# A change to a kernel

A Trainium2 kernel in raw Bass. Each change is traced through the code before it is run; then its result is given, and at the end why.

## The inputs

From the reference program:

~~~python
kernel_name = 'mk_prb_d1_jaxref_r4_7a048c'
~~~

The reference program's inputs, by name, type and shape:

~~~text
L0_attn_x: float32 [16, 512, 256]
L0_attn_w_down_q: float32 [128, 256]
L0_attn_w_down_kv: float32 [128, 256]
L0_attn_w_up_q: float32 [1024, 128]
L0_attn_w_up_k: float32 [1024, 128]
L0_attn_w_up_v: float32 [1024, 128]
L0_attn_w_out: float32 [256, 1024]
L0_attn_ln_scale: float32 [256]
L0_attn_ln_bias: float32 [256]
L0_ffn_centroids: float32 [8, 256]
L0_ffn_ln_g: float32 [256]
L0_ffn_ln_b: float32 [256]
L0_ffn_w1: float32 [8, 256, 1024]
L0_ffn_b1: float32 [8, 1024]
L0_ffn_w2: float32 [8, 1024, 256]
L0_ffn_b2: float32 [8, 256]
~~~

## The kernel

This version passes the check below. Parts that the changes do not touch are left out, as marked.

~~~python
from contextlib import ExitStack
import numpy as np
import concourse.bass as bass
from concourse import mybir
F32 = mybir.dt.float32
F32R = mybir.dt.float32r
I32 = mybir.dt.int32
ACT = mybir.ActivationFunctionType
ALU = mybir.AluOpType
AX = mybir.AxisListType
RADD = bass.bass_isa.ReduceOp.add
P = 128
S = 512
D = 256
KD = D // P
H = 16
DH = 64
L = 128
PAIRS = H // 2
TQ = S // P
E = 8
FF = 1024
NF = FF // P
EPS = 1e-5
SCALE = 1.0 / 8.0
BIG = -3.0e38
SHIFTS = [28, 25, 22, 19, 16, 13, 10, 7, 4, 1, 0]
CANDS = 7
MROWS = 2 * TQ
def layer_norm_stage(nc, t, a, B):
    sem = {}
    with ExitStack() as c:
        def sb(name, shape, dt=F32):
            return c.enter_context(nc.sbuf_tensor(name, shape, dt))
        for n in (*(f"{w}{k}" for w in ("x_loaded", "stored") for k in range(4)), "stats_ready", "aggr_ready", "rows_ready", "z_ready", "base_ready",
                  "zt_full", "norm_ready", "score_full", "score_copied", "tile_full", "tile_copied", "pool_step", "passed"):
            sem[n] = c.enter_context(nc.semaphore("ln_" + n))
        GB = min(4, B)
        x = sb("ln_x", [P, GB, TQ, D])
        st = sb("ln_stats", [P, GB, TQ, 6])
        mv = sb("ln_mv", [P, GB, TQ, 2])
        tmp = sb("ln_tmp", [P, 8, GB, TQ])
        rows = sb("ln_rows", [P, 3, GB, TQ])
        zb = sb("ln_zb", [P, GB, TQ, 2 * D])
        normT = sb("ln_normT", [P, 2, KD, S])
        scoreT = sb("ln_scoreT", [E, 2, S])
        ps_z = c.enter_context(nc.psum_tensor("ln_ps_z", [P, 2, KD, S], F32))
        ps_s = c.enter_context(nc.psum_tensor("ln_ps_s", [E, 2, S], F32))
        ps_t = c.enter_context(nc.psum_tensor("ln_ps_t", [P, 2, S], F32))
        raw = {n: sb("raw_" + n, s) for n, s in
               (("wq", [P, 2, H * DH]), ("wk", [P, 2, H * DH]), ("wv", [P, H * DH]), ("wd", [P, KD, 2, L]))}
        loads = [
            (raw["wq"][:], a["wq"]), (raw["wk"][:], a["wk"]), (raw["wv"][:], a["wv"]),
            (raw["wd"][:, :, 0], a["wdqT"].rearrange("(k p) l -> p k l", p=P)),
            (raw["wd"][:, :, 1], a["wdkvT"].rearrange("(k p) l -> p k l", p=P)),
            (t["wo"][:], a["woT"].rearrange("(h p) d -> p h d", p=P)),
            (t["cos"][:], a["cos"]), (t["sin"][:], a["sin"]), (t["own"][:], a["own_tile"]),
            (t["gb"][:, 0], a["attn_g"]), (t["gb"][:, 1], a["attn_b"]),
        ]
        weights_loaded, weights_rounded, weights_split = [
            c.enter_context(nc.semaphore("weights_" + n)) for n in ("loaded", "rounded", "split")]
        block = c.enter_context(nc.Block())
        ROWS0, SLOT0 = GB, 2
        @block.sync
        def _(sp):
            with sp.Fori(0, B // GB) as i:
                for k in range(GB):
                    sp.wait_ge(sem["base_ready"], GB * i + k + 1)
                    sp.wait_ge(sem["z_ready"], GB * i + k + 1)
                    sp.dma_start(x[:, k], t["x"][GB * i + k].rearrange("(t p) d -> p t d", p=P)).then_inc(sem[f"x_loaded{k}"], 16)
                for k in range(GB):
                    sp.wait_ge(sem["z_ready"], GB * i + k + 1 + ROWS0)
                    sp.wait_ge(sem["base_ready"], GB * i + k + 1 + ROWS0)
                    sp.dma_start(t["rows_by_seq"][GB * i + k], zb[:, k]).then_inc(sem[f"stored{k}"], 16)
            for k in range(GB):
                sp.wait_ge(sem[f"stored{k}"], 16 * (B // GB) + 16)
        @block.vector
        def _(dve):
            with dve.Fori(0, B // GB) as i:
                for k in range(GB):
                    dve.wait_ge(sem[f"x_loaded{k}"], 16 * i + 16)
                    for q in range(TQ):
                        last = nc.vector.bn_stats(st[:, k, q], x[:, k, q])
                last.then_inc(sem["stats_ready"], 1)
                dve.wait_ge(sem["stats_ready"], i + 1)
                dve.sem_inc(sem["passed"], 1)
                for k in range(GB):
                    for q in range(TQ):
                        last = nc.vector.bn_aggr(mv[:, k, q], st[:, k, q])
                last.then_inc(sem["aggr_ready"], 1)
                dve.wait_ge(sem["rows_ready"], i + 1)
                for k in range(GB):
                    dve.wait_ge(sem[f"stored{k}"], 16 * i + 16)
                    for q in range(TQ):
                        last = nc.vector.tensor_scalar(zb[:, k, q, 0:D], x[:, k, q], mv[:, k, q, 0:1],
                                                       rows[:, 0, k, q:q + 1], ALU.subtract, ALU.mult)
                    last.then_inc(sem["z_ready"], 1)
                for k in range(GB + 1):
                    if k < GB:
                        dve.wait_ge(sem["score_full"], GB * i + k + 1 + SLOT0)
                        nc.vector.tensor_copy(scoreT[:, k % 2], ps_s[:, k % 2]).then_inc(sem["score_copied"], 1)
                    if k:
                        j = k - 1
                        dve.wait_ge(sem["tile_full"], GB * i + j + 1)
                        nc.vector.tensor_copy(
                            t["scores"][:, :, bass.ds((GB * i + j) * TQ, TQ)],
                            ps_t[:, j % 2, 0:TQ * E].rearrange("p (t e) -> p e t", e=E)).then_inc(sem["tile_copied"], 1)
            dve.wait_ge(weights_loaded, 16 * len(loads))
            names = ("wq", "wk", "wv", "wd")
            for name in names:
                nc.vector.tensor_copy(t[name][:, 0], raw[name][:]).then_inc(weights_rounded, 1)
            for n, name in enumerate(names):
                dve.wait_ge(weights_rounded, n + 1)
                nc.vector.tensor_tensor(t[name][:, 1], raw[name][:], t[name][:, 0].bitcast(F32), ALU.subtract).then_inc(weights_split, 1)
        @block.gpsimd
        def _(pool):
            nc.gpsimd.memset(tmp[:, 7], -0.5).then_inc(sem["pool_step"], 1)
            pool.sem_inc(sem["base_ready"], ROWS0)
            pool.sem_inc(sem["z_ready"], ROWS0)
            for k in range(GB):
                pool.sem_inc(sem[f"stored{k}"], 16)
            with pool.Fori(0, B // GB) as i:
                pool.wait_ge(sem["aggr_ready"], i + 1)
                mean = mv[:, :, :, 0]
                var = mv[:, :, :, 1]
                steps = [
                    lambda: nc.gpsimd.tensor_scalar(tmp[:, 0], var, EPS, None, ALU.add),
                    lambda: nc.gpsimd.tensor_tensor(tmp[:, 1], tmp[:, 0], tmp[:, 7], ALU.pow),
                    lambda: nc.gpsimd.tensor_tensor(tmp[:, 2], var, tmp[:, 1], ALU.mult),
                    lambda: nc.gpsimd.tensor_tensor(tmp[:, 3], tmp[:, 2], tmp[:, 1], ALU.mult),
                    lambda: nc.gpsimd.tensor_scalar(tmp[:, 4], tmp[:, 3], EPS, None, ALU.add),
                    lambda: nc.gpsimd.tensor_tensor(tmp[:, 5], tmp[:, 4], tmp[:, 7], ALU.pow),
                    lambda: nc.gpsimd.tensor_tensor(rows[:, 0], tmp[:, 5], tmp[:, 1], ALU.mult),
                    lambda: nc.gpsimd.tensor_scalar(rows[:, 1], tmp[:, 1], 2.0, 1.0, ALU.mult, ALU.add),
                    lambda: nc.gpsimd.tensor_tensor(tmp[:, 6], mean, tmp[:, 1], ALU.mult),
                ]
                for j, step in enumerate(steps):
                    pool.wait_ge(sem["pool_step"], 9 * i + j + 1)
                    pool.sem_inc(sem["passed"], 1)
                    step().then_inc(sem["pool_step"], 1)
                pool.wait_ge(sem["pool_step"], 9 * i + 10)
                pool.sem_inc(sem["passed"], 1)
                nc.gpsimd.tensor_scalar(rows[:, 2], tmp[:, 6], -2.0, None, ALU.mult).then_inc(sem["rows_ready"], 1)
        @block.scalar
        def _(act):
            for dst, src in loads:
                act.dma_start(dst, src).then_inc(weights_loaded, 16)
            with act.Fori(0, B // GB) as i:
                act.wait_ge(sem["rows_ready"], i + 1)
                for j in range(GB + 1):
                    if j < GB:
                        act.wait_ge(sem[f"stored{j}"], 16 * i + 16)
                        for q in range(TQ):
                            last = nc.scalar.activation(zb[:, j, q, D:2 * D], x[:, j, q], ACT.Identity,
                                                        bias=rows[:, 2, j, q:q + 1], scale=rows[:, 1, j, q:q + 1])
                        last.then_inc(sem["base_ready"], 1)
                    if j:
                        k = j - 1
                        act.wait_ge(sem["zt_full"], GB * i + k + 1)
                        act.wait_ge(sem["score_full"], GB * i + k + 1)
                        for kd in range(KD):
                            last = nc.scalar.activation(normT[:, k % 2, kd], ps_z[:, k % 2, kd], ACT.Identity,
                                                        bias=t["ffn_b"][:, kd:kd + 1], scale=t["ffn_g"][:, kd:kd + 1])
                        last.then_inc(sem["norm_ready"], 1)
        @block.tensor
        def _(pe):
            for name in ("norm_ready", "score_copied", "tile_copied", "score_full"):
                pe.sem_inc(sem[name], SLOT0)
            with pe.Fori(0, B // GB) as i:
                for j in range(GB + 2):
                    if j < GB:
                        n = GB * i + j
                        pe.wait_ge(sem["z_ready"], n + 1 + ROWS0)
                        pe.wait_ge(sem["norm_ready"], n + 1)
                        for kd in range(KD):
                            for q in range(TQ):
                                last = nc.tensor.transpose(ps_z[:, j % 2, kd, q * P:(q + 1) * P],
                                                           zb[:, j, q, kd * P:(kd + 1) * P], t["ident"][:])
                        last.then_inc(sem["zt_full"], 1)
                    if 0 <= j - 1 < GB:
                        k = j - 1
                        n = GB * i + k
                        pe.wait_ge(sem["norm_ready"], n + 1 + SLOT0)
                        pe.wait_ge(sem["score_copied"], n + 1)
                        for kd in range(KD):
                            last = nc.tensor.matmul(ps_s[:, k % 2], t["centT"][:, kd], normT[:, k % 2, kd],
                                                    start=(kd == 0), stop=(kd == KD - 1))
                        last.then_inc(sem["score_full"], 1)
                    if 0 <= j - 2 < GB:
                        k = j - 2
                        n = GB * i + k
                        pe.wait_ge(sem["score_copied"], n + 1 + SLOT0)
                        pe.wait_ge(sem["tile_copied"], n + 1)
                        pe.sem_inc(sem["passed"], 1)
                        for q in range(TQ):
                            last = nc.tensor.transpose(ps_t[:, k % 2, q * E:(q + 1) * E],
                                                       scoreT[:, k % 2, q * P:(q + 1) * P], t["ident"][0:E, 0:E])
                        last.then_inc(sem["tile_full"], 1)
def attention_stage(nc, t, a, B):
    R = F32R
    NT = B * S // P
    C = B * S // E
    assert B == 2 * E
    with ExitStack() as c:
        def sb(name, shape, dt=F32):
            return c.enter_context(nc.sbuf_tensor("at_" + name, shape, dt))
        def sem(name):
            return c.enter_context(nc.semaphore("at_" + name))
        wq, wk, wv, wd, wo, cos, sin, own, gb = [t[n] for n in ("wq", "wk", "wv", "wd", "wo", "cos", "sin", "own", "gb")]
        zr = sb("zr", [P, TQ, D])
        h32 = sb("h32", [P, 2, S])
        hs = sb("hs", [P, 2, KD, S], R)
        cl = sb("cl", [P, 2, 2, S], R)
        V = sb("V", [P, TQ, H * DH])
        rot = sb("rot", [P, 4, S])
        qr = sb("qr", [P, S])
        kr = sb("kr", [P, S])
        kA = sb("kA", [P, 2, 2, S], R)
        kB = sb("kB", [P, 2, 2, S], R)
        qC = sb("qC", [P, 2, 2, S], R)
        qD = sb("qD", [P, 2, 2, S], R)
        mx = sb("mx", [P, MROWS])
        probs = sb("probs", [P, 2, TQ, 2, S])
        psum_k = sb("psum_k", [P, 2, S])
        den_t = sb("den_t", [P, S])
        rec_col = sb("rec_col", [P, S // 32])
        rec = sb("rec", [P, S])
        oT = sb("oT", [P, PAIRS, S])
        v = sb("rt_v", [P, NT])
        avail = sb("rt_avail", [P, NT])
        pen = sb("rt_pen", [P, NT])
        w = sb("rt_work", [P, 10, NT])
        ge = sb("rt_ge", [P, CANDS, NT])
        cand = sb("rt_cand", [P, CANDS], I32)
        cur = sb("rt_cur", [P, 2], I32)
        step = sb("rt_step", [P, 1], I32)
        cnt = sb("rt_cnt", [P, CANDS])
        tot = sb("rt_tot", [P, CANDS])
        flags = sb("rt_flags", [P, CANDS])
        one = sb("rt_one", [P, 8])
        nrem = sb("rt_nrem", [P, 2])
        pos = sb("rt_pos", [P, NT])
        posi = sb("rt_posi", [P, NT], I32)
        ring = [c.enter_context(nc.psum_tensor(f"at_ring{i}", [P, 2, S], F32)) for i in range(2)]
        mb = c.enter_context(nc.psum_tensor("at_maxima", [P, 2, S], F32))
        po = c.enter_context(nc.psum_tensor("at_out", [P, S], F32))
        xb = c.enter_context(nc.psum_tensor("at_mixed", [P, S], F32))
        ring_full, ring_read = sem("ring_full"), sem("ring_read")
        x_full, x_read = sem("x_full"), sem("x_read")
        m_full, m_read = sem("m_full"), sem("m_read")
        mt_full, m_rows = sem("mt_full"), sem("m_rows")
        pv_full, o_done = sem("pv_full"), sem("o_done")
        out_full, out_done = sem("out_full"), sem("out_done")
        qr_ready, kr_ready = sem("qr_ready"), sem("kr_ready")
        hi_ready, kb_ready = sem("hi_ready"), sem("kb_ready")
        alo_ready, qlo_ready = sem("alo_ready"), sem("qlo_ready")
        summed = sem("summed")
        rec_step = sem("rec_step")
        h32_ready, hhi_ready, hlo_ready = sem("h32_ready"), sem("hhi_ready"), sem("hlo_ready")
        c32_ready, chi_ready, clo_ready = sem("c32_ready"), sem("chi_ready"), sem("clo_ready")
        z_loaded, res_loaded, res_stored, reload = sem("z_loaded"), sem("res_loaded"), sem("res_stored"), sem("reload")
        rt_step, rt_asked, rt_count, rt_total, rt_list, rt_rows, rt_scattered = [
            sem("rt_" + n) for n in ("step", "asked", "count", "total", "list", "rows", "scattered")]
        start = sem("start")
        PV0, SUM0, O0, OUT0, STORED0 = 2, 6, 1, 1, 16
        PER_SEQ = TQ + PAIRS * TQ + 2
        def ring_local(b, kind, p=0, kt=0):
            last = isinstance(b, int) and b == B - 1
            if kind == "V":
                return kt
            if kind == "z":
                return TQ + 5 * TQ
            if kind == "c":
                return TQ + 6 * TQ + 1
            return TQ + TQ * p + kt + (0 if last else (p >= 5) + (p >= 6))
        def ring_at(b, kind, p=0, kt=0):
            return 2 + PER_SEQ * b + ring_local(b, kind, p, kt)
        def x_order(kind):
            order = []
            for p in range(PAIRS):
                order += [("den", p - 1)] if p else []
                order += [(w, p + 2) for w in ("qA", "qB", "kA", "kB")] if p + 2 < PAIRS or kind != "odd_last" else []
                order += [("list", j) for j in range(2) if LIST_AT.get((kind, j)) == p]
            return order + [("den", PAIRS - 1)]
        LIST_AT = {("odd", 0): 4, ("odd", 1): 5, ("even_last", 1): 0}
        KINDS = ("even", "odd", "even_last", "odd_last")
        X = {kind: {u: n for n, u in enumerate(x_order(kind))} for kind in KINDS}
        X_EVEN, X_ODD, X_EVEN_LAST = [len(X[kind]) for kind in KINDS[:3]]
        def x_uses(i, odd, last):
            before = 8 + (X_EVEN + X_ODD) * i + ((X_EVEN_LAST if last else X_EVEN) if odd else 0)
            return before, ("odd" if odd else "even") + ("_last" if last else "")
        def x_at(xs, use):
            return xs[0] + X[xs[1]][use]
        ROUNDS = len(SHIFTS)
        SUMS = ROUNDS + 2
        assert SUMS - 1 == PAIRS + LIST_AT["odd", 0]
        def each_pair(engine, body):
            with engine.Fori(0, E - 1) as i:
                body(i, 0, False)
                body(i, 1, False)
            body(E - 1, 0, True)
            body(E - 1, 1, True)
        WHAT = {"qA": (wq, 0, 0), "qB": (wq, 1, 0), "kA": (wk, 0, 1), "kB": (wk, 1, 1)}
        block = c.enter_context(nc.Block())
        @block.sync
        def _(sp):
            def load_z(b):
                sp.dma_start(zr[:], t["rows_by_seq"][b][:, :, 0:D]).then_inc(z_loaded, 16)
            def body(i, odd, last_two):
                b, last = 2 * i + odd, last_two and odd == 1
                if not last:
                    sp.wait_ge(res_stored, 16 * b + STORED0)
                    sp.sem_inc(reload, 1)
                    load_z(b + 1)
                    sp.wait_ge(ring_full, ring_at(b, "z") + 1)
                else:
                    sp.wait_ge(res_stored, 16 * b + STORED0)
                sp.sem_inc(reload, 1)
                sp.dma_start(zr[:], t["rows_by_seq"][b][:, :, D:2 * D]).then_inc(res_loaded, 16)
                sp.wait_ge(out_done, b + 1 + OUT0)
                sp.dma_start(t["rows_by_seq"][b][:, :, D:2 * D], zr[:]).then_inc(res_stored, 16)
            load_z(0)
            sp.wait_ge(ring_full, 1)
            sp.sem_inc(res_stored, STORED0)
            each_pair(sp, body)
            sp.wait_ge(res_stored, 16 * B + STORED0)
        @block.tensor
        def _(pe):
            T = nc.tensor
            def mm3(dst, w, x, first, last):
                T.matmul(dst, w[0], x[0], start=first, stop=False)
                T.matmul(dst, w[0], x[1], start=False, stop=False)
                return T.matmul(dst, w[1], x[0], start=False, stop=last)
            def ring_slot(n, local):
                if not (isinstance(n, int) and n < 2):
                    pe.wait_ge(ring_read, n - 1)
                return ring[local % 2]
            def transpose_z(b, n):
                pe.wait_ge(z_loaded, 16 * b + 16)
                slot = ring_slot(n, 0)
                for kd in range(KD):
                    for q in range(TQ):
                        last = T.transpose(slot[:, kd, q * P:(q + 1) * P], zr[:, q, kd * P:(kd + 1) * P], t["ident"][:])
                last.then_inc(ring_full, 1)
            def latents(b, n):
                pe.wait_ge(hlo_ready, b + 1)
                pe.wait_ge(hhi_ready, b + 1)
                slot = ring_slot(n, 1)
                for w in range(2):
                    for kd in range(KD):
                        last = mm3(slot[:, w], [wd[:, i, kd, w] for i in range(2)], [hs[:, i, kd] for i in range(2)],
                                   kd == 0, kd == KD - 1)
                last.then_inc(ring_full, 1)
            def values(b):
                for kt in range(TQ):
                    slot = ring_slot(ring_at(b, "V", 0, kt), kt)
                    for n in range(2):
                        last = mm3(slot[:, n], [cl[:, i, 1, kt * P:(kt + 1) * P] for i in range(2)],
                                   [wv[:, i, n * S:(n + 1) * S] for i in range(2)], True, True)
                    last.then_inc(ring_full, 1)
            def project(n, what, p, seq):
                if n is not None:
                    pe.wait_ge(x_read, n)
                if p % PAIRS == 0 and what == "qA":
                    pe.wait_ge(clo_ready, seq + 1)
                    pe.wait_ge(chi_ready, seq + 1)
                w, swap, which = WHAT[what]
                cols = slice((p % PAIRS) * P, (p % PAIRS + 1) * P)
                mm3(xb[:], [w[:, i, swap, cols] for i in range(2)], [cl[:, i, which] for i in range(2)],
                    True, True).then_inc(x_full, 1)
            def maxima(g, p, j, b=None):
                par, head = p % 2, j // 2
                if not (isinstance(g, int) and g == 0 and j == 0):
# ... lines 374 to 380 left out
                for i in range(2):
                    q = 2 * (j % 2) + i
                    last = T.matmul(mb[:, i], qC[:, par, head, q * P:(q + 1) * P], kA[:, par, head], start=True, stop=True)
                last.then_inc(m_full, 1)
            def maxima_rows(g):
                pe.wait_ge(m_read, 4 * g + 4)
                T.transpose(mb[0:MROWS, 0, 0:P], mx[:], t["ident"][:]).then_inc(mt_full, 1)
            def scores(b, g, p, kt):
# ... lines 389 to 396 left out
                for head in range(2):
                    T.matmul(slot[:, head], kA[:, par, head, keys], qC[:, par, head], start=True, stop=False)
                    last = T.matmul(slot[:, head], kB[0:DH + MROWS, par, head, keys], qD[0:DH + MROWS, par, head],
                                    start=False, stop=True)
                last.then_inc(ring_full, 1)
            def times_v(b, g, p, kt):
# ... lines 403 to 411 left out
            def denominators(xs, g, p):
                pe.wait_ge(x_read, x_at(xs, ("den", p)))
                pe.wait_ge(summed, 3 * g + 3 + SUM0)
                for head in range(2):
                    last = T.matmul(xb[head * DH:(head + 1) * DH], t["ones"][:, 0:DH], psum_k[:, head], start=True, stop=True)
                last.then_inc(x_full, 1)
            def earlier(xs, e, j):
                pe.wait_ge(x_read, x_at(xs, ("list", j)))
                pe.wait_ge(rt_list, 2 * e + (1 if xs[1] == "even_last" else j + 1))
                T.matmul(xb[:, 0:NT], t["before"][:], w[:, 8 + j], start=True, stop=True)
                T.matmul(xb[:, NT:2 * NT], t["ones"][:], w[:, 8 + j], start=True, stop=True).then_inc(x_full, 1)
            def out_pair(b, p):
                pe.wait_ge(o_done, PAIRS * b + p + 1 + O0)
                for q in range(TQ):
                    last = T.matmul(mb[:, q // 2, (q % 2) * D:(q % 2 + 1) * D], oT[:, p, q * P:(q + 1) * P], wo[:, p],
                                    start=(p == 0 and q % 2 == 0), stop=(p == PAIRS - 1), skip_group_check=True)
                if p == PAIRS - 1:
                    last.then_inc(out_full, 1)
            def body(i, odd, last_two):
                b, last = 2 * i + odd, last_two and odd == 1
                xs = x_uses(i, odd, last_two)
                values(b)
                for p in range(PAIRS):
                    g = PAIRS * b + p
                    prev = (b, g - 1, p - 1)
                    ahead = not last or p + 2 < PAIRS
                    nxt = not last or p + 1 < PAIRS
                    def proj(what):
                        if ahead:
                            project(x_at(xs, (what, p + 2)), what, p + 2, b + (p + 2) // PAIRS)
                    def mxs(j):
                        if nxt:
                            maxima(g + 1, p + 1, j, b)
                    if p:
                        times_v(*prev, 0)
                        times_v(*prev, 1)
                    scores(b, g, p, 0)
                    scores(b, g, p, 1)
                    if p:
                        denominators(xs, g - 1, p - 1)
                    mxs(0)
                    proj("qA")
                    if p:
                        times_v(*prev, 2)
                    mxs(1)
                    proj("qB")
                    scores(b, g, p, 2)
                    mxs(2)
                    proj("kA")
                    if p:
                        times_v(*prev, 3)
                    mxs(3)
                    scores(b, g, p, 3)
                    proj("kB")
                    if nxt:
                        maxima_rows(g + 1)
                    if p == 4 and not last:
                        transpose_z(b + 1, ring_at(b, "z"))
                    if p == 5 and not last:
                        latents(b + 1, ring_at(b, "c"))
                    for j in range(2):
                        if LIST_AT.get((xs[1], j)) == p:
                            earlier(xs, i, j)
                g = PAIRS * b + PAIRS - 1
                pe.wait_ge(m_rows, g + 1 if last else g + 2)
                for p in range(PAIRS - 2):
                    out_pair(b, p)
                for kt in range(TQ):
                    times_v(b, g, PAIRS - 1, kt)
                denominators(xs, g, PAIRS - 1)
                for p in (PAIRS - 2, PAIRS - 1):
                    out_pair(b, p)
# ... lines 484 to 491 left out
            maxima_rows(0)
            each_pair(pe, body)
        @block.scalar
        def _(act):
            A = nc.scalar
# ... lines 497 to 530 left out
            def rounded_k(p):
                par = p % 2
                for head in range(2):
                    last = A.copy(kB[0:DH, par, head], kr[head * DH:(head + 1) * DH])
                last.then_inc(kb_ready, 1)
            def exps(b, g, p, kt):
# ... lines 537 to 541 left out
                A.activation(probs[:, p % 2, kt], ring[ring_local(b, "S", p, kt) % 2][:], ACT.Exp, scale=SCALE).then_inc(ring_read, 1)
            def body(i, odd, last_two):
                b, last = 2 * i + odd, last_two and odd == 1
                xs = x_uses(i, odd, last_two)
                for kt in range(TQ):
                    n = ring_at(b, "V", 0, kt)
                    act.wait_ge(ring_full, n + 1)
                    if kt == 0:
                        act.wait_ge(pv_full, PAIRS * b + PV0)
                    A.copy(V[:, kt].rearrange("p (n s) -> p n s", n=2), ring[kt % 2][:]).then_inc(ring_read, 1)
                for p in range(PAIRS):
                    g = PAIRS * b + p
                    nxt = not last or p + 1 < PAIRS
                    done = ring_at(b, "V") if p == 0 else ring_at(b, "S", p - 1, TQ - 1) + 1
                    if nxt:
                        rounded(g + 1, p + 1, 0, done)
                    exps(b, g, p, 0)
                    if nxt:
                        rounded(g + 1, p + 1, 1, None)
                    exps(b, g, p, 1)
                    if nxt:
                        rounded_k(p + 1)
                    exps(b, g, p, 2)
                    exps(b, g, p, 3)
                    if p == 4 and not last:
                        normed(b + 1, ring_at(b, "z"))
                    if p == 5 and not last:
                        latent(b + 1, ring_at(b, "c"), x_at(xs, ("kB", PAIRS - 1)) + 1)
# ... lines 570 to 574 left out
            rounded_k(0)
            each_pair(act, body)
        @block.vector
        def _(dve):
            V_ = nc.vector
            steps, first_step = [0], [0]
            neg, K, thr = one[:, 0:1], one[:, 1:2], cur[:, 0:1]
            def link(ins):
                ins.then_inc(rt_step, 1)
                steps[0] += 1
                dve.wait_ge(rt_step, first_step[0] + steps[0])
            def route_sign(e):
                s = t["scores"][:, bass.ds(e, 1), :].rearrange("p o t -> p (o t)")
                link(V_.tensor_tensor(v[:], s, avail[:], ALU.mult))
                link(V_.tensor_tensor(v[:], v[:], pen[:], ALU.add))
                link(V_.tensor_scalar(w[:, 0], v[:], 0.0, None, ALU.is_ge, ALU.add, accum_out=cnt[:, 0:1]))
                dve.sem_inc(rt_count, 1)
# ... lines 592 to 643 left out
            def route_place(xs):
                prefix(xs, 1)
                link(V_.tensor_scalar(w[:, 5], w[:, 5], nrem[:, 1:2], None, ALU.add))
                link(V_.tensor_tensor(w[:, 5], w[:, 5], w[:, 9], ALU.mult))
                link(V_.tensor_tensor(pos[:], pos[:], w[:, 5], ALU.add))
            def route_remove():
                link(V_.tensor_tensor(avail[:], avail[:], w[:, 9], ALU.subtract))
                link(V_.tensor_scalar(pen[:], avail[:], -BIG, BIG, ALU.mult, ALU.add))
                link(V_.tensor_scalar(nrem[:, 0:1], nrem[:, 0:1], -float(C), None, ALU.add))
                link(V_.tensor_scalar(nrem[:, 1:2], nrem[:, 1:2], float(C), None, ALU.add))
            STEPS = 3 + 9 + 6 * ROUNDS + 8 + 1 + 3 + 3 + 3 + 3 + 4
# ... lines 655 to 682 left out
            def k_rest(g, p, head):
                par, s = p % 2, slice(head * DH, (head + 1) * DH)
                o = slice((1 - head) * DH, (2 - head) * DH)
                dve.wait_ge(hi_ready, 2 * g + head + 1)
                V_.tensor_tensor(kA[o, par, head], kr[s], kA[s, par, head].bitcast(F32), ALU.subtract).then_inc(alo_ready, 1)
            def q_rest(g, p):
                V_.tensor_tensor(qD[0:DH, p % 2, 1], qr[DH:P], qC[DH:P, p % 2, 1].bitcast(F32), ALU.subtract).then_inc(qlo_ready, 1)
            def reduce(g, j):
                dve.wait_ge(m_full, 4 * g + j + 1)
                V_.tensor_reduce(mx[:, 2 * j:2 * j + 2], mb[:], AX.X, ALU.max, negate=True).then_inc(m_read, 1)
            def rotate(n, what, g):
                dve.wait_ge(x_full, n + 1)
# ... lines 695 to 697 left out
                V_.tensor_tensor(rot[:, (0 if q else 2) + (what[1] == "B")], xb[:], (sin if what[1] == "B" else cos)[:],
                                 ALU.mult).then_inc(x_read, 1)
# ... lines 700 to 705 left out
            def den_rows(xs, g, p):
                dve.wait_ge(x_full, x_at(xs, ("den", p)) + 1)
                V_.transpose(den_t[:], xb[:]).then_inc(x_read, 1)
            def reciprocals(xs, g, p):
                dve.wait_ge(x_read, x_at(xs, ("den", p)) + 1)
                V_.reciprocal(rec_col[:], den_t[:, ::32]).then_inc(rec_step, 1)
                dve.wait_ge(rec_step, 2 * g + 1)
                V_.transpose(rec[:], rec_col[:].unsqueeze(2).broadcast_to([P, S // 32, 32])).then_inc(rec_step, 1)
            def normalise(b, last, g, p):
# ... lines 715 to 718 left out
                V_.tensor_tensor(oT[:, p], po[:], rec[:], ALU.mult).then_inc(o_done, 1)
            def body(i, odd, last_two):
                b, last = 2 * i + odd, last_two and odd == 1
                xs = x_uses(i, odd, last_two)
                for p in range(PAIRS):
                    g = PAIRS * b + p
                    ahead = not last or p + 2 < PAIRS
                    nxt = not last or p + 1 < PAIRS
                    def turn(what):
                        if ahead:
                            rotate(x_at(xs, (what, p + 2)), what, g + 2)
                    def red(j):
                        if nxt:
                            reduce(g + 1, j)
                    route_first(i, xs, last_two, PAIRS * odd + p)
                    if nxt:
                        k_rest(g + 1, p + 1, 0)
                    if p:
                        den_rows(xs, g - 1, p - 1)
                    red(0)
                    if nxt:
                        k_rest(g + 1, p + 1, 1)
                    turn("qA")
                    if p:
                        reciprocals(xs, g - 1, p - 1)
                    red(1)
                    turn("qB")
                    if nxt:
                        q_rest(g + 1, p + 1)
                    red(2)
                    turn("kA")
                    red(3)
                    if p:
                        normalise(b, last, g - 1, p - 1)
                    turn("kB")
                    if nxt:
                        row_maxima(g + 1, p + 1)
                    route_second(i, xs, last_two, PAIRS * odd + p)
                g = PAIRS * b + PAIRS - 1
                den_rows(xs, g, PAIRS - 1)
                reciprocals(xs, g, PAIRS - 1)
                normalise(b, last, g, PAIRS - 1)
                dve.wait_ge(out_full, b + 1 + OUT0)
                dve.wait_ge(res_loaded, 16 * b + 16)
                V_.tensor_tensor(zr[:].rearrange("p (i q) d -> p i (q d)", i=2), zr[:].rearrange("p (i q) d -> p i (q d)", i=2),
                                 mb[:], ALU.add).then_inc(out_done, 1)
# ... lines 765 to 788 left out
            row_maxima(0, 0)
            each_pair(dve, body)
        @block.gpsimd
        def _(pool):
            G = nc.gpsimd
            def rest(dst, src, hi, ready, n, done):
                pool.wait_ge(ready, n)
                G.tensor_tensor(dst, src, hi.bitcast(F32), ALU.subtract).then_inc(done, 1)
            def q_rest(g, p):
                pool.wait_ge(hi_ready, 2 * g + 1)
                G.tensor_tensor(qD[0:DH, p % 2, 0], qr[0:DH], qC[0:DH, p % 2, 0].bitcast(F32), ALU.subtract).then_inc(qlo_ready, 1)
# ... lines 800 to 811 left out
            def sum_partitions(e, j):
                width = CANDS if 1 <= j <= ROUNDS else 1
                pool.wait_ge(rt_count, SUMS * e + j + 1)
                pool.sem_inc(rt_asked, 1)
                G.partition_all_reduce(tot[:, 0:width], cnt[:, 0:width], P, RADD).then_inc(rt_total, 1)
# ... lines 817 to 822 left out
            def add(b, g, p, kt, free=None):
# ... lines 824 to 830 left out
                G.tensor_tensor(psum_k[:], src, probs[:, p % 2, kt], ALU.add).then_inc(summed, 1)
            def body(i, odd, last_two):
                b, last = 2 * i + odd, last_two and odd == 1
                xs = x_uses(i, odd, last_two)
                for p in range(PAIRS):
                    g = PAIRS * b + p
                    ahead = not last or p + 2 < PAIRS
                    nxt = not last or p + 1 < PAIRS
                    free = xs[0] if p == 0 else x_at(xs, ("den", p - 1)) + 1
                    if nxt:
                        q_rest(g + 1, p + 1)
                    if not last_two and PAIRS * odd + p < SUMS:
                        sum_partitions(i, PAIRS * odd + p)
                    add(b, g, p, 1, free)
                    if ahead:
                        sum_q(x_at(xs, ("qB", p + 2)), g + 2)
                    add(b, g, p, 2)
                    if ahead:
                        sum_k(x_at(xs, ("kB", p + 2)), g + 2)
                    add(b, g, p, 3)
                    if p == 4 and not last:
                        rest(hs[:, 1], h32[:], hs[:, 0], hhi_ready, b + 2, hlo_ready)
                    if p == 5 and not last:
                        rest(cl[:, 1], h32[:], cl[:, 0], chi_ready, b + 2, clo_ready)
                    if last_two:
                        k = PAIRS * odd + p
                        scatter_order(range(NT * (k - 1) // (2 * PAIRS - 1), NT * k // (2 * PAIRS - 1)) if k else ())
# ... lines 858 to 860 left out
            for p in range(2):
                sum_q(4 * p + 1, p)
                sum_k(4 * p + 3, p)
                if p == 0:
                    q_rest(0, 0)
            each_pair(pool, body)
            pool.wait_ge(rt_scattered, 16 * NT)
def ffn_stage(nc, t, a, B):
    R = F32R
    C = B * S // E
    UT = min(S, C)
    TU = UT // P
    UNITS = C // UT
    CT = C // P
    NB = 2 * UNITS
    AHEAD = NB // 2
    out_rows = t["out"].rearrange("b s d -> (b s) d")
    with ExitStack() as c:
        def sb(name, shape, dt=F32):
            return c.enter_context(nc.sbuf_tensor("ff_" + name, shape, dt))
        def sem(name):
            return c.enter_context(nc.semaphore("ff_" + name))
# ... lines 883 to 895 left out
        ps_z = c.enter_context(nc.psum_tensor("ff_ps_z", [P, KD, S], F32))
        ps_h = c.enter_context(nc.psum_tensor("ff_ps_h", [P, 4, S], F32))
        ps_o = c.enter_context(nc.psum_tensor("ff_ps_o", [P, 2, S], F32))
# ... lines 899 to 908 left out
        def acc(q):
            return ps_o[:, q // 2, (q % 2) * D:(q % 2 + 1) * D]
        block = c.enter_context(nc.Block())
        def each(engine_loop, body):
            if E // 2 > 1:
                with engine_loop(0, E // 2 - 1) as i:
                    body(i, False)
            body(E // 2 - 1, True)
        @block.sync
        def _(sp):
            def load(e, k, expert):
                load_small(k, expert)
                sp.dma_start(raw1[:], a["w1"][expert].rearrange("(k p) f -> p k f", p=P)).then_inc(w_loaded, 16)
                sp.dma_start(raw2[:], a["w2"][expert].rearrange("(n p) d -> p n d", p=P)).then_inc(w_loaded, 16)
            def load_small(k, expert):
                src = t["order"].rearrange("(e t p) o -> e p (t o)", p=P, e=E)[expert]
                sp.dma_start(idx[k][:], src, allow_slow_non_contiguous=True).then_inc(small[k], 16)
                sp.dma_start(b1[k][:], a["b1"][expert]).then_inc(small[k], 16)
                sp.dma_start(b2[k][:], a["b2"][expert].unsqueeze(0).broadcast_to([P, D])).then_inc(small[k], 16)
            def body(i, last):
                for k in range(2):
                    if last and k == 1:
                        break
                    e = 2 * i + k
                    sp.wait_ge(w_split, 2 * (e + 1))
                    sp.sem_inc(reload, 1)
                    for u in range(UNITS * (1 - k), UNITS * (2 - k)):
                        sp.wait_ge(scattered[u], 16 * TU * (i + k) + SC0)
                        sp.sem_inc(reload, 1)
                    load(e, 1 - k, e + 1)
            load(0, 0, 0)
            sp.sem_inc(added, A0)
            sp.sem_inc(gelu_done, G0)
            sp.sem_inc(down_done, H0)
            each(sp.Fori, body)
        @block.gpsimd
        def _(pool):
            G = nc.gpsimd
            def gather(i, u):
                i, u = i + u // NB, u % NB
                k, first = u // UNITS, (u % UNITS) * TU
                pool.wait_ge(scattered[u], 16 * TU * i + SC0)
                if u % UNITS == 0:
                    pool.wait_ge(small[k], 48 * (i + 1))
                pool.sem_inc(gather_begun, 1)
                for q in range(TU):
                    G.indirect_dma_start(rows[u][:, q], None, t["rows"],
                                         bass.IndirectOffsetOnAxis(ap=idx[k][:, first + q:first + q + 1], axis=0)
                                         ).then_inc(gathered[u], 16)
            def scatter(i, u):
                k, first = u // UNITS, (u % UNITS) * TU
                pool.wait_ge(added, NB * i + u + 1 + A0)
                pool.sem_inc(scatter_begun, 1)
                for q in range(TU):
                    G.indirect_dma_start(out_rows, bass.IndirectOffsetOnAxis(ap=idx[k][:, first + q:first + q + 1], axis=0),
                                         rows[u][:, q, D:2 * D], None).then_inc(scattered[u], 16)
            def bias(i, u):
                k = u // UNITS
                pool.wait_ge(gathered[u], 16 * TU * (i + 1))
                pool.wait_ge(small[k], 48 * (i + 1))
                G.tensor_tensor(rows[u][:, :, D:2 * D], rows[u][:, :, D:2 * D],
                                b2[k][:].unsqueeze(1).broadcast_to([P, TU, D]), ALU.add).then_inc(biased, 1)
            def rest(i, u):
                n = NB * i + u
                pool.wait_ge(n_hi, n + 1)
                par = u % 2
                G.tensor_tensor(nT[par][:, 1], n32[:], nT[par][:, 0].bitcast(F32), ALU.subtract).then_inc(n_lo, 1)
            def body(i, last):
                for u in range(NB):
                    end = last and u == NB - 1
                    if not (last and u + AHEAD >= NB):
                        gather(i, u + AHEAD)
                    bias(i, u)
                    if not end:
                        rest(i, u + 1)
                    scatter(i, u)
            for u in range(NB):
                pool.dma_start(primer[:, u:u + 1], t["order"][0:P]).then_inc(scattered[u], 16)
            for u in range(AHEAD):
                gather(0, u)
            rest(0, 0)
            each(pool.Fori, body)
            for u in range(NB):
                pool.wait_ge(scattered[u], 16 * TU * (E // 2) + SC0)
        @block.tensor
        def _(pe):
            T = nc.tensor
            def transposed(i, u):
                n = NB * i + u
                i, u = i + u // NB, u % NB
                pe.wait_ge(gathered[u], 16 * TU * (i + 1))
                if not (isinstance(n, int) and n == 0):
                    pe.wait_ge(z_read, n)
                for kd in range(KD):
                    for q in range(TU):
                        last = T.transpose(ps_z[:, kd, q * P:(q + 1) * P], rows[u][:, q, kd * P:(kd + 1) * P], t["ident"][:])
                last.then_inc(z_full, 1)
            def up(i, u, f):
                k, par = u // UNITS, u % 2
                n = NF * (NB * i + u) + f
                if f == 0:
                    pe.wait_ge(n_lo, NB * i + u + 1)
                    pe.wait_ge(w_split, 2 * (2 * i + k) + 2)
                pe.wait_ge(gelu_done, n - 3 + G0)
                dst = ps_h[:, f % 4, 0:UT]
                for kd in range(KD):
                    wt = [w1[k][:, j, kd, f * P:(f + 1) * P] for j in range(2)]
                    x = [nT[par][:, j, kd] for j in range(2)]
                    T.matmul(dst, wt[0], x[0], start=(kd == 0), stop=False)
                    T.matmul(dst, wt[0], x[1], start=False, stop=False)
                    last = T.matmul(dst, wt[1], x[0], start=False, stop=(kd == KD - 1))
                last.then_inc(up_full, 1)
            def down(i, u, f):
                k = u // UNITS
                n = NF * (NB * i + u) + f
                pe.wait_ge(h_lo, n + 1 + L0)
                if f == 0:
                    pe.wait_ge(added, NB * i + u + A0)
                for q in range(TU):
                    x = [hh[:, f % 4, j, q * P:(q + 1) * P] for j in range(2)]
                    wt = [w2[k][:, j, f] for j in range(2)]
                    for m, (xx, ww) in enumerate(((x[0], wt[0]), (x[0], wt[1]), (x[1], wt[0]))):
                        last = T.matmul(acc(q), xx, ww, start=(f == 0 and m == 0 and q % 2 == 0),
                                        stop=(f == NF - 1 and m == 2), skip_group_check=True)
                last.then_inc(down_done, 1)
            def body(i, last):
                for u in range(NB):
                    for f in range(NF):
                        up(i, u, f)
                        if f >= 2:
                            down(i, u, f - 2)
                        if f == 4 and not (last and u == NB - 1):
                            transposed(i, u + 1)
                    down(i, u, NF - 2)
                    down(i, u, NF - 1)
            transposed(0, 0)
            each(pe.Fori, body)
        @block.scalar
        def _(act):
            A = nc.scalar
            def normed(i, u):
                n = NB * i + u
                par = u % 2
                act.wait_ge(z_full, n + 1)
                if not (isinstance(n, int) and n == 0):
                    act.wait_ge(n_lo, n)
                for kd in range(KD):
                    last = A.activation(n32[:, kd], ps_z[:, kd, 0:UT], ACT.Identity, bias=t["ffn_b"][:, kd:kd + 1],
                                        scale=t["ffn_g"][:, kd:kd + 1])
                    last.then_inc(z_read if kd else n32_half, 1)
                act.wait_ge(n32_half, n + 1)
                act.wait_ge(z_read, n + 1)
                A.copy(nT[par][:, 0], n32[:]).then_inc(n_hi, 1)
            def body(i, last):
                for u in range(NB):
                    k = u // UNITS
                    for f in range(NF):
                        n = NF * (NB * i + u) + f
                        act.wait_ge(up_full, n + 1)
                        if f == 0 and u % UNITS == 0:
                            act.wait_ge(small[k], 48 * (i + 1))
                        act.wait_ge(h_lo, n - 1 + L0)
                        A.activation(h32[:, f % 2], ps_h[:, f % 4, 0:UT], ACT.Gelu_apprx_tanh,
                                     bias=b1[k][:, f:f + 1]).then_inc(gelu_done, 1)
                        if f == 4 and not (last and u == NB - 1):
                            normed(i, u + 1)
            normed(0, 0)
            each(act.Fori, body)
        @block.vector
        def _(dve):
            V = nc.vector
            def convert(e, k, part):
                dst, src = ((w1, raw1), (w2, raw2))[part // 2]
                if part == 0:
                    dve.wait_ge(w_loaded, 32 * (e + 1))
                if part % 2 == 0:
                    V.tensor_copy(dst[k][:, 0], src[:]).then_inc(w_rounded, 1)
                else:
                    dve.wait_ge(w_rounded, 2 * e + part // 2 + 1)
                    V.tensor_tensor(dst[k][:, 1], src[:], dst[k][:, 0].bitcast(F32), ALU.subtract).then_inc(w_split, 1)
            def body(i, last):
                for u in range(NB):
                    k = u // UNITS
                    for f in range(NF):
                        n = NF * (NB * i + u) + f
                        dve.wait_ge(gelu_done, n + 1 + G0)
                        dve.wait_ge(down_done, n - 3 + H0)
                        V.tensor_copy(hh[:, f % 4, 0], h32[:, f % 2]).then_inc(h_hi, 1)
                        dve.wait_ge(h_hi, n + 1)
                        V.tensor_tensor(hh[:, f % 4, 1], h32[:, f % 2], hh[:, f % 4, 0].bitcast(F32),
                                        ALU.subtract).then_inc(h_lo, 1)
                        if u % UNITS == UNITS - 1 and 3 <= f <= 6 and not (last and k == 1):
                            dve.wait_ge(added, NB * i + u + A0)
                            convert(2 * i + k + 1, 1 - k, f - 3)
                    dve.wait_ge(down_done, NF * (NB * i + u + 1) + H0)
                    dve.wait_ge(biased, NB * i + u + 1)
                    if TU == 4:
                        o = rows[u][:, :, D:2 * D]
                        last_add = V.tensor_tensor(o, ps_o[:].rearrange("p i (q d) -> p (i q) d", q=2), o, ALU.add)
                    else:
                        for q in range(TU):
                            o = rows[u][:, q, D:2 * D]
                            last_add = V.tensor_tensor(o, acc(q), o, ALU.add)
                    last_add.then_inc(added, 1)
            dve.sem_inc(h_lo, L0)
            for part in range(4):
                convert(0, 0, part)
            each(dve.Fori, body)
def build(nc, B, a, out, stages=4):
    T = B * S
    NT = T // P
    rows = nc.dram_tensor("rows_scratch", (T, 2 * D), F32).ap()
    order = nc.dram_tensor("order_scratch", (T, 1), I32).ap()
    with ExitStack() as c:
        def sb(name, shape, dt=F32):
            return c.enter_context(nc.sbuf_tensor(name, shape, dt))
# ... lines 1125 to 1143 left out
        ):
            t[name] = attention_stack.enter_context(nc.sbuf_tensor("at_" + name, shape, dt))
        scores_stack = c.enter_context(ExitStack())
        def sc(name, shape, dt=F32):
            return scores_stack.enter_context(nc.sbuf_tensor(name, shape, dt))
# ... lines 1149 to 1153 left out
        loaded = c.enter_context(nc.semaphore("consts_loaded"))
        with nc.Block() as block:
            @block.sync
            def _(sp):
                loads = [
                    (t["ident"][:], a["ident"]),
                    (t["before"][:], a["before"]),
                    (t["ones"][:], a["ones"]),
                    (t["ffn_g"][:], a["ffn_g"]),
                    (t["ffn_b"][:], a["ffn_b"]),
                    (t["centT"][:], a["centT"].rearrange("(k p) e -> p k e", p=P)),
                    (t["token_ids"][:], a["token_ids"]),
                    (t["cand_bits"][:], a["cand_bits"]),
                ]
                for dst, src in loads:
                    sp.dma_start(dst, src).then_inc(loaded, 16)
                sp.wait_ge(loaded, 16 * len(loads))
# ... lines 1171 to 1177 left out
def constants(B):
    NT = B * S // P
# ... lines 1180 to 1198 left out
def arrays_of(inputs):
    i = {k: np.asarray(v) for k, v in inputs.items()}
    cc = np.ascontiguousarray
    B = i["L0_attn_x"].shape[0]
    def columns(v):
        return cc(v.reshape(-1, P).T)
# ... lines 1205 to 1216 left out
def kernel(**inputs):
    import concourse.bacc as bacc
    from concourse.bass_utils import run_bass_kernel_spmd
    arrays = arrays_of(inputs)
    B = arrays["x"].shape[0]
    nc = bacc.Bacc("TRN2", target_bir_lowering=False, num_devices=1)
    a = {n: nc.dram_tensor("in_" + n, v.shape, mybir.dt.from_np(v.dtype), kind="ExternalInput").ap() for n, v in arrays.items()}
    out = nc.dram_tensor("out", (B, S, D), F32, kind="ExternalOutput").ap()
# ... lines 1225 to 1228 left out
~~~

## The check

Each version is built for the chip and then run in the instruction-level simulator with its race detector on. The run must end, and the outputs must be finite and agree with the reference within bounds. A version can fail by a data race, a semaphore race, a deadlock, NaN or inf, wrong values, a read of memory that it has not written, or a refusal by the build. The simulator fills memory that was never written with NaN and refuses most reads of bytes that still belong to an earlier tile.

## Change 1, to the kernel above

~~~diff
--- before.py
+++ after.py
@@ -60,23 +60,33 @@
         weights_loaded, weights_rounded, weights_split = [
             c.enter_context(nc.semaphore("weights_" + n)) for n in ("loaded", "rounded", "split")]
         block = c.enter_context(nc.Block())
-        ROWS0, SLOT0 = GB, 2
+        SLOT0 = 2
+        def each(engine, body):
+            if B // GB > 1:
+                with engine.Fori(0, B // GB - 1) as i:
+                    body(i, False)
+            body(B // GB - 1, True)
         @block.sync
         def _(sp):
-            with sp.Fori(0, B // GB) as i:
+            def load(i, k):
+                sp.dma_start(x[:, k], t["x"][GB * i + k].rearrange("(t p) d -> p t d", p=P)).then_inc(sem[f"x_loaded{k}"], 16)
+            def body(i, last):
                 for k in range(GB):
+                    sp.wait_ge(sem["z_ready"], GB * i + k + 1)
+                    sp.sem_inc(sem["passed"], 1)
                     sp.wait_ge(sem["base_ready"], GB * i + k + 1)
-                    sp.wait_ge(sem["z_ready"], GB * i + k + 1)
-                    sp.dma_start(x[:, k], t["x"][GB * i + k].rearrange("(t p) d -> p t d", p=P)).then_inc(sem[f"x_loaded{k}"], 16)
-                for k in range(GB):
-                    sp.wait_ge(sem["z_ready"], GB * i + k + 1 + ROWS0)
-                    sp.wait_ge(sem["base_ready"], GB * i + k + 1 + ROWS0)
+                    sp.sem_inc(sem["passed"], 1)
+                    if not last:
+                        load(i + 1, k)
                     sp.dma_start(t["rows_by_seq"][GB * i + k], zb[:, k]).then_inc(sem[f"stored{k}"], 16)
+            for k in range(GB):
+                load(0, k)
+            each(sp, body)
             for k in range(GB):
                 sp.wait_ge(sem[f"stored{k}"], 16 * (B // GB) + 16)
         @block.vector
         def _(dve):
-            with dve.Fori(0, B // GB) as i:
+            def stats(i):
                 for k in range(GB):
                     dve.wait_ge(sem[f"x_loaded{k}"], 16 * i + 16)
                     for q in range(TQ):
@@ -88,6 +98,7 @@
                     for q in range(TQ):
                         last = nc.vector.bn_aggr(mv[:, k, q], st[:, k, q])
                 last.then_inc(sem["aggr_ready"], 1)
+            def body(i, last):
                 dve.wait_ge(sem["rows_ready"], i + 1)
                 for k in range(GB):
                     dve.wait_ge(sem[f"stored{k}"], 16 * i + 16)
@@ -95,6 +106,8 @@
                         last = nc.vector.tensor_scalar(zb[:, k, q, 0:D], x[:, k, q], mv[:, k, q, 0:1],
                                                        rows[:, 0, k, q:q + 1], ALU.subtract, ALU.mult)
                     last.then_inc(sem["z_ready"], 1)
+                if not last:
+                    stats(i + 1)
                 for k in range(GB + 1):
                     if k < GB:
                         dve.wait_ge(sem["score_full"], GB * i + k + 1 + SLOT0)
@@ -105,6 +118,8 @@
                         nc.vector.tensor_copy(
                             t["scores"][:, :, bass.ds((GB * i + j) * TQ, TQ)],
                             ps_t[:, j % 2, 0:TQ * E].rearrange("p (t e) -> p e t", e=E)).then_inc(sem["tile_copied"], 1)
+            stats(0)
+            each(dve, body)
             dve.wait_ge(weights_loaded, 16 * len(loads))
             names = ("wq", "wk", "wv", "wd")
             for name in names:
@@ -115,8 +130,6 @@
         @block.gpsimd
         def _(pool):
             nc.gpsimd.memset(tmp[:, 7], -0.5).then_inc(sem["pool_step"], 1)
-            pool.sem_inc(sem["base_ready"], ROWS0)
-            pool.sem_inc(sem["z_ready"], ROWS0)
             for k in range(GB):
                 pool.sem_inc(sem[f"stored{k}"], 16)
             with pool.Fori(0, B // GB) as i:
@@ -170,7 +183,7 @@
                 for j in range(GB + 2):
                     if j < GB:
                         n = GB * i + j
-                        pe.wait_ge(sem["z_ready"], n + 1 + ROWS0)
+                        pe.wait_ge(sem["z_ready"], n + 1)
                         pe.wait_ge(sem["norm_ready"], n + 1)
                         for kd in range(KD):
                             for q in range(TQ):
~~~

### Trace

1. The diff, hunk by hunk.
 - The first hunk drops `ROWS0`, keeps `SLOT0 = 2`, and adds `each`, which peels the last trip.
 - Still in the first hunk, sync loads `x[:, k]` for trip 0 up front. It then waits for z and base of (i, k), loads (i+1, k) into `x[:, k]` and stores `zb[:, k]`. It also adds two `passed` increments.
 - The second and third hunks split the vector loop into `stats(i)` (`st`, `mv`, `stats_ready`, `aggr_ready`) and `body(i, last)` (`zb`, `z_ready`, then scores).
 - The fourth puts `if not last: stats(i + 1)` between z and scores.
 - The fifth calls `stats(0)` and `each(dve, body)`.
 - The sixth removes gpsimd's `ROWS0` increments of `base_ready` and `z_ready`.
 - The seventh drops `+ ROWS0` from the tensor engine's `z_ready` wait.

2. Trip counts. `assert B == 2 * E` with `E = 8` gives B = 16. `GB = min(4, B)` is 4, so B // GB = 4. `each` emits `Fori(0, 3)` with `last` False, then `body(3, True)`. The gpsimd, scalar and tensor loops keep `Fori(0, B // GB)`, four trips each.

3. Do the counts agree without `ROWS0`? `z_ready` now comes from vector alone and `base_ready` from scalar alone, both starting at 0.
 - Sync waits for `GB * i + k + 1`: 1 for (0,0), 7 for (1,2), 16 for (3,3).
 - The tensor engine waits for `n + 1`, which means z of sequence n is complete.
 - Gpsimd still adds 16 to `stored{k}`, so `16 * i + 16` holds at i = 0. The final wait of 16 * 4 + 16 = 80 equals 16 from gpsimd plus four stores. The counts agree.

4. Can `load(i + 1, k)` overwrite `x[:, k]` too early? Its readers are bn_stats of trip i, vector's `tensor_scalar` and scalar's Identity.
 - `z_ready` at 4i+k+1 follows the `tensor_scalar`, which itself follows the wait on `stats_ready` and thus bn_stats.
 - `base_ready` at 4i+k+1 follows the scalar reads.
 - Both waits precede the `dma_start` on sync, so the DMA page's rule that an issuing engine must wait before a dependent DMA is met. The overwrite is ordered.

5. Would the intended `stats(i + 1)` make a cycle, since it stands before the score copies? It waits on `x_loaded3`, so on `base_ready` 4i+4, so on scalar's base 3.
 - Scalar does norm 1 before base 3. Norm 1 waits for `zt_full` 4i+2 and `score_full` 4i+2. With the offset of 2, the latter needs only 4i scores, all from earlier trips.
 - On the tensor engine the transposes for j = 1 precede score 0 and need `norm_ready` 4i+2, which is 4i real norms, again earlier trips.
 - No score copy of trip i is needed. The chosen place is free of a cycle.

6. Would gpsimd's next trip overwrite `rows` while scalar still reads it? Gpsimd's trip i+1 starts at `aggr_ready` i+2. In the intended design that comes after all four `x_loaded`, which come after `base_ready` 4i+4. The intended order covers `rows[:, 1]` and `rows[:, 2]`; whether the aggregate is really issued is the next question.

7. Does `if not last: stats(i + 1)` run at trace time? Here is the text of vector's `body(i, last)` in order:
 - `dve.wait_ge(sem["rows_ready"], i + 1)`;
 - for each k and q, `last = nc.vector.tensor_scalar(zb[:, k, q, 0:D], x[:, k, q], ...)`;
 - `last.then_inc(sem["z_ready"], 1)`;
 - `if not last:` and `stats(i + 1)`.

 The parameter `last` is a local name of this function, and the `tensor_scalar` assignment rebinds it. With GB = 4 and TQ = 4, it is rebound sixteen times before the test. At the test it holds the instruction object of k = 3, q = 3, on which `.then_inc` was just called, not the False that `each` passed.

8. What is `not last` then? An ordinary Python object is truthy, so `not last` is False and `stats(i + 1)` is not emitted. Nothing printed gives instruction objects a truth value of their own. The same happens in `body(3, True)`, where skipping was intended. `stats` binds its own local `last`, so it does not restore the caller's name. Sync's `body(i, last)` never assigns `last`, so the loads are still issued there.

9. The run by hand with only `stats(0)` emitted.
 - Start: sync loads x for trip 0. Vector runs `stats(0)`, and `aggr_ready` becomes 1.
 - Trip 0: gpsimd's wait of `i + 1` = 1 passes, and `rows_ready` becomes 1. Vector writes z 0 to 3, so `z_ready` is 4. Scalar writes the bases, so `base_ready` is 4. Sync loads x for trip 1 and stores zb. Scores and tiles of trip 0 complete.
 - Trip 1: vector waits for `rows_ready` >= 2. Only gpsimd's trip 1 increments it, and gpsimd waits for `aggr_ready` >= 2. The only increment of `aggr_ready` is in `stats`, which has no further call in vector's stream.
 - Scalar also waits for `rows_ready` 2, the tensor engine for `z_ready` 5, and sync for `z_ready` 5. All five engines stand still.

10. Does anything fail before that? In trip 0 the order of x, `zb`, `mv` and `rows` is closed by steps 3 and 4 and by the wait for `rows_ready` 1. The unused load into x for trip 1 follows all reads of trip 0. The `passed` semaphore has no waiter in the printed code. `sp.sem_inc` takes the same form as on `reload` in the attention stage. Operand shapes and engines of the compute instructions are unchanged. The left-out lines of `build` concern allocations and later stages and do not add a call of `stats`.

11. Weighing. The new order is sound as designed, but the rebound name `last` removes every `stats(i + 1)`. `aggr_ready` then stays at 1 while trip 1 needs 2, on every schedule. No earlier race or bad read appears in trip 0. The forecast is a hang in the first stage at trip 1, with vector on `rows_ready` and gpsimd on `aggr_ready`.

Verdict before the run: it deadlocks (chance of passing: 3 in 100).

### Result

The version deadlocked.

~~~text
DeadlockException: Deadlock detected!
simulate(): machine quiescent with 5 timeline(s) still parked — deadlock:
  The program has branches, so an instruction said to be still to come may never run.
  Core 0: PL is stuck at I-11492 (FusedRegOps, just before kernel.py:140): ln_aggr_ready (Sem110) is 1 and must be >= 2. Everything found on this core that adds to it has run; DVE I-226 (BNStatsAggregate, kernel.py:99) is the last in program order.
  Core 0: DVE is stuck at I-11485 (FusedRegOps, just before kernel.py:106): ln_rows_ready (Sem111) is 1 and must be >= 2. PL I-431 (TensorScalarPtr, kernel.py:156) adds 1 on each pass of its loop, and PL is stuck in that loop at I-11492.
  Core 0: ACT is stuck at I-11494 (FusedRegOps, just before kernel.py:167): ln_rows_ready (Sem111) is 1 and must be >= 2. PL I-431 (TensorScalarPtr, kernel.py:156) adds 1 on each pass of its loop, and PL is stuck in that loop at I-11492.
  Core 0: PE is stuck at I-523 (EventSemaphore, just before kernel.py:190): ln_z_ready (Sem112) is 4 and must be >= 5. DVE I-243 (TensorScalarPtr, kernel.py:106) adds 1 on each pass of its loop, and DVE is stuck in that loop at I-11485; 7 more instructions would add to it.
  Core 0: SP is stuck at I-90 (EventSemaphore, just before kernel.py:72): ln_z_ready (Sem112) is 4 and must be >= 5. DVE I-243 (TensorScalarPtr, kernel.py:106) adds 1 on each pass of its loop, and DVE is stuck in that loop at I-11485; 7 more instructions would add to it.
~~~

## Trying a fix

Steps 7 to 9 found this fault: vector's `body` rebinds `last`, so `stats(i + 1)` is never emitted. Hence `ln_aggr_ready` is 1 against 2, and `ln_rows_ready` 1 against 2 and `ln_z_ready` 4 against 5 follow. The `tensor_scalar` result needs its own name.

~~~diff
--- before.py
+++ after.py
@@ -104,7 +104,7 @@
                     dve.wait_ge(sem[f"stored{k}"], 16 * i + 16)
                     for q in range(TQ):
-                        last = nc.vector.tensor_scalar(zb[:, k, q, 0:D], x[:, k, q], mv[:, k, q, 0:1],
-                                                       rows[:, 0, k, q:q + 1], ALU.subtract, ALU.mult)
-                    last.then_inc(sem["z_ready"], 1)
+                        last_z = nc.vector.tensor_scalar(zb[:, k, q, 0:D], x[:, k, q], mv[:, k, q, 0:1],
+                                                         rows[:, 0, k, q:q + 1], ALU.subtract, ALU.mult)
+                    last_z.then_inc(sem["z_ready"], 1)
                 if not last:
                     stats(i + 1)
~~~

With `last` left as the flag, `stats` runs for trips 1 to 3 and `aggr_ready` reaches 4. The early statistics need only base 3, which follows norm 1, so no cycle appears. `mv` is rewritten after `rows_ready`, and `rows` only after `base_ready` 4i+4. The remaining risk is a semaphore or data race in trips that the deadlock hid; each wait printed for this stage appears ordered, so a pass is likely. Chance of passing: 88 in 100.

The patched version passed the check.

The run confirms that the early statistics end without deadlock or race in the simulator; the patched version was not run on a chip. The patch cures the fault and gives up nothing of the change. Renaming the parameter of vector's `body` and its test would also do. The forecast's "need only base 3" is false: before `load(i + 1, 3)` sync also waits for `z_ready` at `GB * i + 4`.

## Why change 1 failed

Python scoping is the rule that decides the case: a parameter is a local name, and a later assignment in the same function replaces its value for every test that follows.

In the first kernel the same assignment was harmless: the statistics stood unconditionally at the head of `dve.Fori(0, B // GB)`, and no flag in that loop was named `last`.

A chip would hang as well: the Trainium skill's page "Debugging Trainium Hangs" lists an unsatisfiable set of semaphore waits among the causes (not run).

The trace in hindsight. Steps 7 to 9 decided it. Step 1 is false in its hunk numbers from the second on, up to "The seventh drops `+ ROWS0`": the diff has six hunks. `def stats` is in the first, `stats(i + 1)` in the third, `stats(0)` in the fourth, gpsimd in the fifth, the tensor wait in the sixth. Step 8 rested on a guess about truth value, and the result settles it. The patched version's pass supports step 5's order in the simulator. The message's "7 more instructions" are the other `z_ready` increments. Eight are emitted, four in the loop body and four in the peeled body, less I-243.

To carry over. When a change adds a parameter to a kernel-building function, search that function for assignments to the same name before each use of it. Then count the increments actually emitted for the waits of every trip after the first.
